# A change to a kernel

A Trainium2 kernel in Tile for eight cores. Each change is traced through the code before it is run; then its result is given, and at the end why.

## The inputs

From the reference program:

~~~python
kernel_name = 'mk_hybrid_d1_jaxref_r8_59172a'
~~~

The reference program's inputs, by name, type and shape, before any split over the cores:

~~~text
L0_attn_a_x: bfloat16 [8, 512, 128]
L0_attn_a_Wq: bfloat16 [128, 128]
L0_attn_a_bq: bfloat16 [128]
L0_attn_a_Wk: bfloat16 [128, 128]
L0_attn_a_bk: bfloat16 [128]
L0_attn_a_Wv: bfloat16 [128, 128]
L0_attn_a_bv: bfloat16 [128]
L0_attn_a_Wo: bfloat16 [128, 128]
L0_attn_a_bo: bfloat16 [128]
L0_attn_a_rel_emb: bfloat16 [32, 16]
L0_attn_b_Wq: bfloat16 [128, 128]
L0_attn_b_bq: bfloat16 [128]
L0_attn_b_Wk: bfloat16 [128, 128]
L0_attn_b_bk: bfloat16 [128]
L0_attn_b_Wv: bfloat16 [128, 128]
L0_attn_b_bv: bfloat16 [128]
L0_attn_b_Wp: bfloat16 [128, 128]
L0_attn_b_bp: bfloat16 [128]
L0_ffn_gate_w: bfloat16 [128, 8]
L0_ffn_gate_b: bfloat16 [8]
L0_ffn_w1: bfloat16 [8, 128, 512]
L0_ffn_b1: bfloat16 [8, 512]
L0_ffn_w2: bfloat16 [8, 512, 128]
L0_ffn_b2: bfloat16 [8, 128]
L0_ffn_ws1: bfloat16 [128, 512]
L0_ffn_bs1: bfloat16 [512]
L0_ffn_ws2: bfloat16 [512, 128]
L0_ffn_bs2: bfloat16 [128]
~~~

## The kernel

This version passes the check below.

~~~python
import math
import ml_dtypes
import numpy as np
from concourse import bass, mybir
AF = mybir.ActivationFunctionType
ALU = mybir.AluOpType
AX = mybir.AxisListType
F32 = mybir.dt.float32
BF16 = mybir.dt.bfloat16
P = 128
NB = 4
H = 16
EPS = 1e-5
MASK = -30000.0
SHIFT = 76.0
SCALE = 8 ** (-0.5)
SUM_MIN = math.exp(-60.0)
BIAS_MAX = 12.0
SUM_MAX = 1e37
def input_shard_spec():
    return {"L0_attn_a_x": (("core_a", "core_b", "hbm"), None, None)}
def _consts():
    bf = ml_dtypes.bfloat16
    ident = np.eye(P, dtype=np.float32)
    e = np.zeros((P, 512), np.float32)
    for g in range(4):
        for j in range(4):
            for dd in range(8):
                e[(4 * g + j) * 8 + dd, g * 128 + j * 32 + 1 + dd] = 1.0
                e[(4 * g + j) * 8 + dd, g * 128 + j * 32 + 9 + dd] = -1.0
    r = np.arange(P)
    maskr = np.where(r[:, None] + r[None, :] >= 127, 0.0, MASK)
    hm = (r[:, None] // 32 == np.arange(4)[None, :]).astype(np.float32)
    rows = np.stack([r % 32 == 17, r % 32 == 0], axis=1).astype(np.float32)
    c1 = np.concatenate([ident, e, ident[:, ::-1]], axis=1).astype(bf)
    c2 = np.concatenate([hm, rows, maskr, -ident, -2 * ident], axis=1).astype(bf)
    n = np.arange(384) - 127
    npos = np.maximum(n, 0)
    large = 16 + (
        np.log(np.maximum(npos, 1).astype(np.float32) / np.float32(16))
        / np.float32(math.log(8.0))
        * np.float32(16)
    ).astype(np.int32)
    large = np.minimum(large, 31)
    bucket = np.where(npos < 16, npos, large)
    oh = np.zeros((33, 384 + 512), np.float32)
    oh[bucket, np.arange(384)] += 1.0
    oh[31, 0:384] -= 1.0
    oh[32, 0:384] = np.where(n >= 0, 0.0, MASK)
    for g in range(4):
        for j in range(4):
            oh[4 * g + j, 384 + g * 128 + 32 * j + 17] = 1.0
    return c1, c2, oh.astype(bf)
def kernel(tc, ins, outs):
    nc = tc.nc
    out = outs[0]
    I = {k.replace("L0_", ""): v for k, v in ins.items()}
    c1_np, c2_np, oh_np = _consts()
    c1_d = nc.inline_tensor(c1_np, name="c1_const")
    c2_d = nc.inline_tensor(c2_np, name="c2_const")
    oh_d = nc.inline_tensor(oh_np, name="oh_const")
    fd = nc.dram_tensor("bias_scratch", [16, 384], BF16)
    fx = nc.dram_tensor("bias_exp_scratch", [16, 384], BF16)
    from contextlib import ExitStack
    with ExitStack() as st:
        cp = st.enter_context(tc.sbuf_pool(name="cpool", bufs=1))
        wk = st.enter_context(tc.sbuf_pool(name="wk", bufs=3))
        xp = st.enter_context(tc.sbuf_pool(name="xp", bufs=5))
        ptp = st.enter_context(tc.sbuf_pool(name="ptp", bufs=2))
        big = st.enter_context(tc.psum_pool(name="big", bufs=2))
        fpool = st.enter_context(tc.psum_pool(name="fpool", bufs=2))
        bpool = st.enter_context(tc.psum_pool(name="bpool", bufs=2))
        def fr():
            return fpool.tile([P, 512], F32, tag="fr", name="fr")
        def bk():
            return bpool.tile([P, 512], F32, tag="bk", name="bk")
        main = ExitStack()
        main.enter_context(tc.block(schedule_with_timeline_sim=True))
        x_sb = cp.tile([P, NB, P], BF16, name="x_sb")
        nc.sync.dma_start(out=x_sb[:], in_=I["attn_a_x"][:, :, :].rearrange("o (b p) d -> p (o b) d", p=P))
        rel = cp.tile([33, 16], BF16, name="rel")
        nc.sync.dma_start(out=rel[0:32, :], in_=I["attn_a_rel_emb"][:, :])
        oh = cp.tile([33, 896], BF16, name="oh")
        nc.sync.dma_start(out=oh[:], in_=oh_d[:, :])
        wa = cp.tile([P, 4, P], BF16, name="wa")
        bqc = cp.tile([P, 2], BF16, name="bqc")
        nc.sync.dma_start(out=wa[:, 1, :], in_=I["attn_a_Wk"][:, :])
        c1 = cp.tile([P, 768], BF16, name="c1")
        nc.sync.dma_start(out=c1[:], in_=c1_d[:, :])
        nc.sync.dma_start(out=wa[:, 0, :], in_=I["attn_a_Wq"][:, :])
        c2 = cp.tile([P, 390], BF16, name="c2")
        nc.sync.dma_start(out=c2[:], in_=c2_d[:, :])
        nc.sync.dma_start(out=bqc[:, 0:1], in_=I["attn_a_bq"][:].unsqueeze(1))
        nc.sync.dma_start(out=wa[:, 2, :], in_=I["attn_a_Wv"][:, :])
        ident = c1[:, 0:P]
        flip = c1[:, 640:768]
        hm = c2[:, 0:4]
        row17 = c2[:, 4:5]
        row0 = c2[:, 5:6]
        maskr = c2[:, 6:134]
        nid1 = c2[:, 134:262]
        nid2 = c2[:, 262:390]
        bvc = cp.tile([P, 2], BF16, name="bvc")
        bo = cp.tile([1, 2, P], BF16, name="bo")
        nhalf = cp.tile([P, 1], F32, name="nhalf")
        nc.gpsimd.memset(nhalf[:], -0.5)
        nc.vector.memset(rel[32:33, :], 0.5 / SCALE)
        ones = cp.tile([1, P], BF16, name="ones")
        nc.vector.memset(ones[:], 1.0)
        onesc = cp.tile([P, 1], BF16, name="onesc")
        nc.vector.memset(onesc[:], 1.0)
        junk = cp.tile([1, 8], F32, name="junk")
        nc.vector.memset(junk[:], 0.0)
        nc.scalar.activation(out=junk[:], in_=junk[:], func=AF.Exp)
        zero = cp.tile([P, 1], BF16, name="zero")
        nc.vector.memset(zero[:], 0.0)
        qbd = [cp.tile([P, 4, 4, P], BF16, name=f"qbd{i}") for i in range(NB)]
        for i in (3,):
            nc.scalar.copy(out=qbd[i][:].rearrange("p g j q -> p (g j q)"), in_=zero[:].to_broadcast([P, 2048]))
        xn0 = [xp.tile([P, P], BF16, tag="xn", name="xn") for b in range(NB)]
        mv4 = cp.tile([P, NB, 2], F32, name="mv4")
        def first_norm():
            for b in range(NB):
                stt = wk.tile([P, 6], F32, tag="stt", name="stt")
                nc.vector.bn_stats(out=stt[:], in_=x_sb[:, b, :])
                nc.vector.bn_aggr(out=mv4[:, b, :], in_=stt[:])
            ve4 = cp.tile([P, NB], F32, name="ve4")
            rs4 = cp.tile([P, NB], F32, name="rs4")
            ve = nc.vector.tensor_scalar(out=ve4[:].unsqueeze(2), in0=mv4[:, :, 1:2], scalar1=EPS, scalar2=None, op0=ALU.add)
            for h in (slice(0, 2), slice(2, 4)):
                pw = nc.gpsimd.tensor_tensor(out=rs4[:, h], in0=ve4[:, h], in1=nhalf[:].to_broadcast([P, 2]), op=ALU.pow)
            for b in range(NB):
                nc.vector.tensor_scalar(
                    out=xn0[b][:], in0=x_sb[:, b, :], scalar1=mv4[:, b, 0:1], scalar2=rs4[:, b : b + 1], op0=ALU.subtract, op1=ALU.mult
                )
            return ve, pw
        nc.gpsimd.memset(qbd[0][:], 0.0)
        ve, pw = first_norm()
        ps = bk()
        nc.tensor.matmul(ps[0:16, 0:384], rel[:], oh[:, 0:384], start=True, stop=True)
        fe = cp.tile([16, 384], BF16, name="fe")
        nc.scalar.mul(fe[:], ps[0:16, 0:384], 2.0 * SCALE)
        nc.sync.dma_start(out=fd[:, :], in_=fe[:])
        fex = cp.tile([16, 384], BF16, name="fex")
        nc.scalar.activation(out=fex[:], in_=ps[0:16, 0:384], func=AF.Exp, scale=SCALE)
        tb = cp.tile([P, H, 2, P], BF16, name="tb")
        base = fd[:, :]
        for hh in range(2):
            src = bass.AP(base.tensor, hh * 8 * 384, [[1, P], [384, 8], [1, 2 * P]])
            nc.sync.dma_start(out=tb[:, 8 * hh : 8 * hh + 8, :, :].rearrange("p h t q -> p h (t q)"), in_=src)
        nc.sync.dma_start(out=fx[:, :], in_=fex[:])
        etb = cp.tile([P, H, P], BF16, name="etb")
        src = bass.AP(fx[:, :].tensor, P, [[1, P], [384, H], [1, P]])
        nc.sync.dma_start(out=etb[:], in_=src)
        nc.sync.dma_start(out=wa[:, 3, :], in_=I["attn_a_Wo"][:, :])
        with tc.issue_after(ve.ins):
            bmx = cp.tile([16, 1], F32, name="bmx")
            nc.vector.reduce_max(out=bmx[:], in_=ps[0:16, 0:384], axis=AX.X)
            cvec = cp.tile([16, 1], BF16, name="cvec")
            nc.vector.tensor_scalar(
                out=cvec[:], in0=bmx[:], scalar1=2.0 * SCALE, scalar2=-2.0 * SHIFT, op0=ALU.mult, op1=ALU.add
            )
            bok = cp.tile([16, 1], F32, name="bok")
            nc.vector.tensor_scalar(out=bok[:], in0=bmx[:], scalar1=BIAS_MAX / SCALE, scalar2=None, op0=ALU.is_le)
        kb_ = cp.tile([P, 2, 4], F32, name="kb_")
        qbias = cp.tile([P, 2, 2, 4], F32, name="qbias")
        ps = bk()
        for g in range(4):
            nc.tensor.matmul(ps[:, g : g + 1], oh[0:16, 384 + g * P : 384 + g * P + P], cvec[:], start=True, stop=True)
        nc.vector.tensor_tensor(out=kb_[:, 0, :], in0=ps[:, 0:4], in1=row0.to_broadcast([P, 4]), op=ALU.add)
        def q_bias(l):
            ps = bk()
            for g in range(4):
                nc.tensor.matmul(ps[:, g : g + 1], c1[:, P + g * P : 2 * P + g * P], bqc[:, l : l + 1], start=True, stop=True)
            nc.vector.tensor_copy(out=qbias[:, l, 1, :], in_=ps[:, 0:4])
            nc.vector.tensor_tensor(out=qbias[:, l, 0, :], in0=ps[:, 0:4], in1=row17.to_broadcast([P, 4]), op=ALU.add)
        wqk = cp.tile([P, 2, 2, 512], BF16, name="wqk")
        wv = cp.tile([P, 2, P], BF16, name="wv")
        wo = cp.tile([P, 2, P], BF16, name="wo")
        def keep_warm(mm, n):
            with tc.issue_after(mm.ins):
                ps = bk()
                for _ in range(n):
                    nc.tensor.matmul(ps[:, 0:P], ident, c1[:, 0:P], start=True, stop=True)
        for i in (1, 0):
            ps = fr()
            mm = nc.tensor.matmul(ps[:], wa[:, i, :], c1[:, P:640], start=True, stop=True)
            nc.scalar.copy(out=wqk[:, 0, i, :], in_=ps[:])
        ps = fr()
        nc.tensor.matmul(ps[:, 0:P], wa[:, 2, :], ident, start=True, stop=True)
        nc.scalar.copy(out=wv[:, 0, :], in_=ps[:, 0:P])
        q_bias(0)
        vaug = []
        for l in range(2):
            row = []
            for b in range(NB):
                v = cp.tile([P, H, 9], BF16, name=f"vaug{l}{b}")
                nc.vector.memset(v[:, :, 8:9], 1.0)
                row.append(v)
            vaug.append(row)
        kbd = []
        for l in range(2):
            t = cp.tile([P, 4, 4, NB], BF16, name=f"kbd{l}")
            nc.vector.memset(t[:], 0.0)
            kbd.append(t)
        bm = []
        for i in range(2):
            t = cp.tile([P, 4, P], BF16, name=f"bm{i}")
            nc.vector.memset(t[:], 0.0)
            bm.append(t)
        nc.vector.memset(qbd[1][:], 0.0)
        with tc.issue_after(pw.ins):
            nc.gpsimd.memset(qbd[2][:], 0.0)
        chk = cp.tile([P, 2, NB, H], F32, name="chk")
        w1 = cp.tile([P, 9, 512], BF16, name="w1")
        w1b = cp.tile([P, 9, 512], BF16, name="w1b")
        gw = cp.tile([P, 2, 8], BF16, name="gw")
        w2 = cp.tile([P, 9, 4, P], BF16, name="w2")
        b2 = cp.tile([P, P], BF16, name="b2")
        wb = cp.tile([P, 4, P], BF16, name="wb")
        w1a = cp.tile([P, 9, 512], BF16, name="w1a")
        gf = cp.tile([P, 8], F32, name="gf")
        gh = cp.tile([P, 8], BF16, name="gh")
        gl = cp.tile([P, 8], BF16, name="gl")
        bvf = cp.tile([P, 2], F32, name="bvf")
        xnm, cpad = [], []
        def later_loads():
            nc.sync.dma_start(out=bvc[:, 0:1], in_=I["attn_a_bv"][:].unsqueeze(1))
            nc.sync.dma_start(out=bo[:, 0, :], in_=I["attn_a_bo"][:].unsqueeze(0))
            nc.sync.dma_start(out=bvc[:, 1:2], in_=I["attn_b_bv"][:].unsqueeze(1))
            nc.sync.dma_start(out=bo[:, 1, :], in_=I["attn_b_bp"][:].unsqueeze(0))
            nc.sync.dma_start(out=bqc[:, 1:2], in_=I["attn_b_bq"][:].unsqueeze(1))
            N = P - 1
            nc.gpsimd.memset(w1b[96:P, :, :], 0.0)
            nc.gpsimd.memset(gw[96:P, 1, :], 0.0)
            nc.sync.dma_start(out=w1[0:N, 8, :], in_=I["ffn_ws1"][0:N, :])
            nc.sync.dma_start(out=w1[N:P, 8, :], in_=I["ffn_bs1"][:].unsqueeze(0))
            nc.sync.dma_start(out=w1b[0:N, 8, :], in_=I["ffn_ws1"][N, :].partition_broadcast(N))
            nc.sync.dma_start(out=w1[0:N, 0:8, :], in_=I["ffn_w1"][:, 0:N, :].rearrange("e d h -> d e h"))
            nc.sync.dma_start(out=w1[N:P, 0:8, :], in_=I["ffn_b1"][:, :].unsqueeze(0))
            nc.sync.dma_start(out=w1b[0:N, 0:8, :], in_=I["ffn_w1"][:, N, :].partition_broadcast(N))
            nc.sync.dma_start(out=gw[0:N, 0, :], in_=I["ffn_gate_w"][0:N, :])
            nc.sync.dma_start(out=gw[N:P, 0, :], in_=I["ffn_gate_b"][:].unsqueeze(0))
            nc.sync.dma_start(out=gw[0:N, 1, :], in_=I["ffn_gate_w"][N, :].partition_broadcast(N))
            nc.sync.dma_start(out=w2[:, 8, :, :], in_=I["ffn_ws2"][:, :].rearrange("(p c) d -> p c d", c=4))
            nc.sync.dma_start(out=w2[:, 0:8, :, :], in_=I["ffn_w2"][:, :, :].rearrange("e (p c) d -> p e c d", c=4))
            nc.gpsimd.memset(b2[:], 0.0)
            nc.sync.dma_start(out=b2[0:8, :], in_=I["ffn_b2"][:, :])
            nc.sync.dma_start(out=b2[8:9, :], in_=I["ffn_bs2"][:].unsqueeze(0))
            for i, w in enumerate(["Wq", "Wk", "Wv", "Wp"]):
                nc.sync.dma_start(out=wb[:, i, :], in_=I["attn_b_" + w][:, :])
            for b in range(NB):
                t = cp.tile([P, P], BF16, name=f"xnm{b}")
                nc.gpsimd.memset(t[:, 127:128], 1.0)
                xnm.append(t)
            for b in range(NB):
                t = cp.tile([P, P], BF16, name=f"cpad{b}")
                nc.gpsimd.memset(t[:], 0.0)
                nc.gpsimd.memset(t[:, 8:9], 1.0)
                cpad.append(t)
        def gate_weights():
            nc.gpsimd.tensor_tensor(out=gf[:], in0=gw[:, 0, :], in1=gw[:, 1, :], op=ALU.subtract)
            nc.gpsimd.tensor_copy(out=gh[:], in_=gf[:])
            nc.gpsimd.tensor_tensor(out=gl[:], in0=gf[:], in1=gh[:], op=ALU.subtract)
        def expert_weights(es):
            for e in es:
                nc.vector.tensor_tensor(out=w1a[:, e, :], in0=w1[:, e, :], in1=w1b[:, e, :], op=ALU.subtract)
        def layer_b_weights():
            nc.gpsimd.memset(wqk[:, 1, :, :], 0.0)
            for i in range(2):
                dst = wqk[:, 1, i, :].rearrange("p (h c) -> p h c", c=32)
                src = wb[:, i, :].rearrange("p (h c) -> p h c", c=8)
                nc.gpsimd.tensor_copy(out=dst[:, :, 1:9], in_=src)
                nc.gpsimd.tensor_scalar(out=dst[:, :, 9:17], in0=src, scalar1=-1.0, scalar2=None, op0=ALU.mult)
            nc.gpsimd.tensor_copy(out=wv[:, 1, :], in_=wb[:, 2, :])
            nc.gpsimd.tensor_copy(out=wo[:, 1, :], in_=wb[:, 3, :])
            q_bias(1)
            nc.vector.tensor_copy(out=kb_[:, 1, :], in_=row0.to_broadcast([P, 4]))
            nc.vector.scalar_tensor_tensor(
                out=kb_[:, 1, :], in0=row17.to_broadcast([P, 4]), scalar=-2.0 * SHIFT, in1=kb_[:, 1, :], op0=ALU.mult, op1=ALU.add
            )
        def layernorm(x_ap, out_ap, width):
            stt = wk.tile([P, 6], F32, tag="stt", name="stt")
            nc.vector.bn_stats(out=stt[:], in_=x_ap)
            mv = wk.tile([P, 2], F32, tag="mv", name="mv")
            nc.vector.bn_aggr(out=mv[:], in_=stt[:])
            ve = wk.tile([P, 1], F32, tag="ve", name="ve")
            nc.vector.tensor_scalar(out=ve[:], in0=mv[:, 1:2], scalar1=EPS, scalar2=None, op0=ALU.add)
            rs = wk.tile([P, 1], F32, tag="rs", name="rs")
            ins = nc.gpsimd.tensor_tensor(out=rs[:], in0=ve[:], in1=nhalf[:], op=ALU.pow)
            nc.vector.tensor_scalar(
                out=out_ap, in0=x_ap[:, 0:width], scalar1=mv[:, 0:1], scalar2=rs[:], op0=ALU.subtract, op1=ALU.mult
            )
            return ins
        def transpose_to(dst, src, pool, tag, perm=None, add=None, act=False):
            pt = pool.tile([P, P], BF16, tag=tag, name="tp")
            nc.tensor.transpose(pt[:], src, ident if perm is None else perm)
            if act:
                nc.scalar.copy(out=dst, in_=pt[:])
            elif add is None:
                nc.vector.tensor_copy(out=dst, in_=pt[:])
            else:
                nc.vector.tensor_scalar(out=dst, in0=pt[:], scalar1=add, scalar2=None, op0=ALU.add)
        class Attention:
            def __init__(self, l, xs, xouts, exact):
                self.l, self.xs, self.xouts, self.exact = l, xs, xouts, exact
                self.xn, self.xnT, self.kT, self.qT, self.qp, self.qd, self.pts = {}, {}, {}, {}, {}, {}, {}
            def is_exact(self, qb):
                return self.exact or (self.l == 0 and qb == 0)
            def ln(self, qb):
                self.xn[qb] = xp.tile([P, P], BF16, tag="xn", name="xn")
                return layernorm(self.xs[qb], self.xn[qb][:], P)
            def kv(self, qb, act=False, pool=None):
                l = self.l
                xnT = self.xnT[qb] = xp.tile([P, P], BF16, tag="xnT", name="xnT")
                pool, tag = (fpool, "fr") if pool is None else pool
                transpose_to(xnT[:], self.xn[qb][:], pool, tag, flip, act=act)
            def kv2(self, qb, act=False, vact=False, ps=None, ps2=None, values=True):
                l, xnT = self.l, self.xnT[qb]
                ps = fr() if ps is None else ps
                for g in range(4):
                    nc.tensor.matmul(ps[:, g * P : (g + 1) * P], wqk[:, l, 1, g * P : (g + 1) * P], xnT[:], start=True, stop=True)
                kT = self.kT[qb] = cp.tile([P, 4, P], BF16, name=f"kT{qb}", tag=f"kT{l}{qb}")
                self.add_rows(kT, ps, kb_[:, l, :], act)
                if values:
                    self.v(qb, vact, ps2)
                if not self.exact:
                    ks = wk.tile([P, 4, 1], BF16, tag="ks", name="ks")
                    nc.vector.reduce_max(out=ks[:], in_=kT[:], axis=AX.X)
                    nc.vector.tensor_tensor(
                        out=kbd[l][:, :, :, qb : qb + 1],
                        in0=ks[:].unsqueeze(2).to_broadcast([P, 4, 4, 1]),
                        in1=hm.unsqueeze(1).unsqueeze(3).to_broadcast([P, 4, 4, 1]),
                        op=ALU.mult,
                    )
            def v(self, qb, act=False, ps=None):
                ps = fr() if ps is None else ps
                nc.tensor.matmul(ps[:, 0:P], self.xnT[qb][:], wv[:, self.l, :], start=True, stop=True)
                (nc.scalar.copy if act else nc.vector.tensor_copy)(
                    out=vaug[self.l][qb][:, :, 0:8], in_=ps[:, 0:P].rearrange("p (h c) -> p h c", c=8)
                )
            def add_rows(self, out, ps, rows, act):
                if act:
                    for g in range(4):
                        nc.scalar.activation(
                            out=out[:, g, :], in_=ps[:, g * P : (g + 1) * P], func=AF.Identity, bias=rows[:, g : g + 1]
                        )
                else:
                    nc.vector.tensor_tensor(
                        out=out[:],
                        in0=ps[:].rearrange("p (g q) -> p g q", g=4),
                        in1=rows.unsqueeze(2).to_broadcast([P, 4, P]),
                        op=ALU.add,
                    )
            def by_head(self, qb, qT, act=False):
                qd = self.qd[qb]
                done = []
                for j in range(4):
                    rows = slice(32 * j, 32 * j + 32)
                    if act and j == 2:
                        nc.scalar.copy(out=qd[rows, :, j, :], in_=qT[rows, :, :])
                        continue
                    eng = nc.vector if j < 2 and (self.l == 0 or qb == 3) else nc.gpsimd
                    done.append(eng.tensor_copy(out=qd[rows, :, j, :], in_=qT[rows, :, :]))
                return done[1], done[-1]
            def q(self, qb, act=False, pq=None):
                l, nk, exact = self.l, qb + 1, self.is_exact(qb)
                xnT = self.xnT[qb]
                pq = fr() if pq is None else pq
                for g in range(4):
                    mm = nc.tensor.matmul(
                        pq[:, g * P : (g + 1) * P], wqk[:, l, 0, g * P : (g + 1) * P], xnT[:, ::-1], start=True, stop=True
                    )
                qT = self.qT[qb] = wk.tile([P, 4, P], BF16, tag="qT", name="qT")
                self.add_rows(qT, pq, qbias[:, l, 1 if exact else 0, :], act)
                if not exact:
                    qp = self.qp[qb] = wk.tile([P, 4, P], BF16, tag="qp", name="qp")
                    nc.vector.tensor_scalar(out=qp[:], in0=qT[:], scalar1=0.0, scalar2=None, op0=ALU.max)
                return mm
            def q2(self, qb):
                l, nk, exact, qT = self.l, qb + 1, self.is_exact(qb), self.qT[qb]
                qd = self.qd[qb] = qbd[qb]
                bmt = bm[qb % 2]
                bmv = bmt[:].rearrange("p g (j c) -> p g j c", c=32)
                if exact:
                    self.by_head(qb, qT)
                    um = wk.tile([P, 4, 4, NB], BF16, tag="um", name="um")
                    for g in range(4):
                        for kb in range(nk):
                            bp = bk()
                            adds = self.band(g, kb, qb, True)
                            if adds is not None:
                                nc.tensor.matmul(bp[:], ident, adds, start=True, stop=False)
                            for j in range(4):
                                nc.tensor.matmul(
                                    bp[:, j * P : (j + 1) * P],
                                    qd[:, g, j, :],
                                    self.kT[kb][:, g, :],
                                    start=adds is None,
                                    stop=adds is None or j == 3,
                                )
                            nc.vector.reduce_max(
                                out=um[:, g, :, kb : kb + 1], in_=bp[:].rearrange("p (j k) -> p j k", j=4), axis=AX.X
                            )
                    nc.vector.reduce_max(out=bmv[:, :, :, 0:1], in_=um[:, :, :, 0:nk], axis=AX.X)
                else:
                    qp = self.qp[qb]
                    pb = fr()
                    pbv = pb[:, 0:64].rearrange("p (g j s) -> p g j s", g=4, j=4)
                    for g in range(4):
                        mm = nc.tensor.matmul(pb[:, g * 16 : g * 16 + 16], qp[:, g, :], kbd[l][:, g, :, :], start=True, stop=True)
                    nc.vector.reduce_max(out=bmv[:, :, :, 0:1], in_=pbv[:, :, :, 0:nk], axis=AX.X)
                    return mm
            def q3(self, qb, act=False):
                exact, qT, bmt = self.is_exact(qb), self.qT[qb], bm[qb % 2]
                pn = fr()
                for g in range(4):
                    nc.tensor.matmul(pn[:, g * P : (g + 1) * P], bmt[:, g, :], nid1 if exact else nid2, start=True, stop=True)
                nc.vector.tensor_tensor(out=qT[:], in0=pn[:].rearrange("p (g q) -> p g q", g=4), in1=qT[:], op=ALU.add)
                return self.by_head(qb, qT, act)
            def fronts(self, *qbs):
                for step in (self.ln, self.kv, self.kv2, self.q, self.q2, self.q3):
                    for qb in qbs:
                        step(qb)
            def pairs(self, qb):
                us = [(g, kb) for g in range(4) for kb in range(qb + 1)]
                if self.l == 0 and qb == 1:
                    us.sort(key=lambda u: u[1])
                return [us[i : i + 2] for i in range(0, len(us), 2)]
            def band(self, g, kb, qb, adds):
                if self.l == 0:
                    return tb[:, 4 * g : 4 * g + 4, qb - kb, :] if kb == qb or (adds and kb == qb - 1) else None
                return maskr.unsqueeze(1).to_broadcast([P, 4, P]) if adds and kb == qb else None
            def score(self, qb):
                l = self.l
                qd = self.qd[qb]
                self.pts[qb] = {}
                for i, units in enumerate(self.pairs(qb)):
                    bp = big.tile([P, 2, 512], F32, tag="big", name="st")
                    for u, (g, kb) in enumerate(units):
                        adds = self.band(g, kb, qb, self.exact)
                        if adds is not None:
                            nc.tensor.matmul(bp[:, u, :], ident, adds, start=True, stop=False)
                        nc.tensor.matmul(bp[:, u, :], self.kT[kb][:, g, :], qd[:, g, :, :], start=adds is None, stop=True)
                    pt = ptp.tile([P, 2, 4, P], BF16, tag=f"pt{i}", name=f"pt{i}")
                    nc.scalar.activation(
                        out=pt[:].rearrange("p u j q -> p u (j q)"), in_=bp[:], func=AF.Exp, scale=0.5 if l == 0 else 0.5 * SCALE
                    )
                    for u, (g, kb) in enumerate(units):
                        self.pts[qb][(g, kb)] = pt[:, u, :, :]
                        if l == 0 and not self.exact and kb == qb - 1:
                            nc.gpsimd.tensor_tensor(
                                out=pt[:, u, :, :], in0=pt[:, u, :, :], in1=etb[:, 4 * g : 4 * g + 4, :], op=ALU.mult
                            )
                        if l == 1 and not self.exact and kb == qb:
                            nc.gpsimd.affine_select(
                                out=pt[:, u, :, :],
                                in_=pt[:, u, :, :],
                                pattern=[[0, 4], [1, P]],
                                compare_op=ALU.is_ge,
                                fill=0.0,
                                base=-127,
                                channel_multiplier=1,
                            )
            def back(self, qb):
                l, nk = self.l, qb + 1
                po = bk()
                for g in range(4):
                    for j in range(4):
                        h = 4 * g + j
                        for kb in range(nk):
                            nc.tensor.matmul(
                                po[:, h * 9 : h * 9 + 9],
                                self.pts[qb][(g, kb)][:, j, :],
                                vaug[l][kb][:, h, :],
                                start=kb == 0,
                                stop=kb == qb,
                            )
                pov = po[:, 0:144].rearrange("p (h c) -> p h c", c=9)
                sums = chk[:, l, qb, :].unsqueeze(2)
                nc.vector.tensor_scalar(out=sums, in0=pov[:, :, 8:9], scalar1=1e-30, scalar2=None, op0=ALU.max)
                rc = wk.tile([P, H, 1], F32, tag="rc", name="rc")
                nc.vector.reciprocal(out=rc[:], in_=sums)
                ao = wk.tile([P, P], BF16, tag="ao", name="ao")
                nc.vector.tensor_tensor(
                    out=ao[:].rearrange("p (h c) -> p h c", c=8), in0=pov[:, :, 0:8], in1=rc[:].to_broadcast([P, H, 8]), op=ALU.mult
                )
                aoT = wk.tile([P, P], BF16, tag="aoT", name="aoT")
                transpose_to(aoT[:], ao[:], bpool, "bk", add=bvf[:, l : l + 1])
                py = bk()
                nc.tensor.matmul(py[:, 0:P], ones, bo[:, l, :], start=True, stop=False)
                nc.tensor.matmul(py[:, 0:P], aoT[:], wo[:, l, :], start=False, stop=True)
                nc.vector.tensor_tensor(out=self.xouts[qb], in0=py[:, 0:P], in1=self.xs[qb], op=ALU.add)
        class Moe:
            PAIRS = [(0, 1), (2, 3), (4, 5), (6, 7), (8,)]
            def __init__(self, b, xs, xouts):
                self.b, self.x, self.xout = b, xs[b], xouts[b]
            def front(self):
                b = self.b
                self.xnT = xnT = wk.tile([P, P], BF16, tag="xnTm", name="xnTm")
                layernorm(self.x, xnm[b][:, 0:127], 127)
                transpose_to(xnT[:], xnm[b][:], fpool, "fr")
                pl = fr()
                nc.tensor.matmul(pl[:, 0:8], xnT[:], gh[:], start=True, stop=False)
                nc.tensor.matmul(pl[:, 0:8], xnT[:], gl[:], start=False, stop=True)
                lg = wk.tile([P, 8], F32, tag="lg", name="lg")
                nc.vector.tensor_copy(out=lg[:], in_=pl[:, 0:8])
                mx = wk.tile([P, 8], F32, tag="mx", name="mx")
                nc.vector.max(out=mx[:], in_=lg[:])
                d = wk.tile([P, 1], F32, tag="d", name="d")
                nc.vector.tensor_tensor(out=d[:], in0=mx[:, 0:1], in1=mx[:, 1:2], op=ALU.subtract)
                v = wk.tile([P, 8], F32, tag="v", name="v")
                nc.vector.tensor_scalar(out=v[:], in0=lg[:], scalar1=mx[:, 1:2], scalar2=0.5, op0=ALU.is_ge, op1=ALU.mult)
                u = wk.tile([P, 8], F32, tag="u", name="u")
                nc.vector.scalar_tensor_tensor(
                    out=u[:], in0=lg[:], scalar=mx[:, 0:1], in1=v[:], op0=ALU.is_ge, op1=ALU.subtract
                )
                self.route = u, v, d
                self.acc = self.x
                self.todo = []
            def gates(self):
                b = self.b
                u, v, d = self.route
                th = wk.tile([P, 1], F32, tag="th", name="th")
                nc.scalar.activation(out=th[:], in_=d[:], func=AF.Tanh, scale=0.5)
                c = self.c = wk.tile([P, 8], F32, tag="c", name="c")
                nc.vector.scalar_tensor_tensor(out=c[:], in0=u[:], scalar=th[:], in1=v[:], op0=ALU.mult, op1=ALU.add)
            def bias(self):
                b = self.b
                nc.vector.tensor_copy(out=cpad[b][:, 0:8], in_=self.c[:])
                cT = self.cT = wk.tile([P, P], BF16, tag="cT", name="cT")
                transpose_to(cT[:], cpad[b][:], fpool, "fr")
            def experts(self, i):
                es = self.PAIRS[i]
                n = len(es)
                hp = big.tile([P, 2, 4, P], F32, tag="big", name="hp")
                for k, e in enumerate(es):
                    for ch in range(4):
                        nc.tensor.matmul(hp[:, k, ch, :], w1a[:, e, ch::4], self.xnT[:], start=True, stop=True)
                hs = wk.tile([P, 2, 4, P], BF16, tag="hs", name="hs")
                nc.scalar.activation(out=hs[:, 0:n, :, :], in_=hp[:, 0:n, :, :], func=AF.Gelu)
                if i == 0:
                    self.gates()
                if i == 2:
                    self.bias()
                self.todo.append((es, hs))
                if i > 0:
                    self.second()
                if i == 4:
                    self.second()
            def second(self):
                es, hs = self.todo.pop(0)
                py = bk()
                for k, e in enumerate(es):
                    o = py[:, k * P : (k + 1) * P]
                    for ch in range(4):
                        nc.tensor.matmul(o, hs[:, k, ch, :], w2[:, e, ch, :], start=ch == 0, stop=(ch == 3 and e != 8))
                    if e == 8:
                        nc.tensor.matmul(o, self.cT[:], b2[:], start=False, stop=True)
                for k, e in enumerate(es):
                    o = py[:, k * P : (k + 1) * P]
                    if e == 8:
                        nc.vector.tensor_tensor(out=self.xout, in0=o, in1=self.acc, op=ALU.add)
                    else:
                        acc = wk.tile([P, P], F32, tag="acc", name="acc")
                        nc.vector.scalar_tensor_tensor(
                            out=acc[:], in0=o, scalar=self.c[:, e : e + 1], in1=self.acc, op0=ALU.mult, op1=ALU.add
                        )
                        self.acc = acc[:]
        xs0 = [x_sb[:, b, :] for b in range(NB)]
        def blocks(name):
            ts = [cp.tile([P, P], F32, name=f"{name}{b}") for b in range(NB)]
            return [t[:] for t in ts]
        x1, x2, x3 = blocks("x1_"), blocks("x2_"), blocks("x3_")
        PIECES = [(0, 1), (2,), (3,)]
        mine = [cp.tile([P, len(bs) * P + (2 if i == 0 else 0)], BF16, name=f"mine{i}") for i, bs in enumerate(PIECES)]
        every = [cp.tile([P, 8, len(bs) * P + (2 if i == 0 else 0)], BF16, name=f"every{i}") for i, bs in enumerate(PIECES)]
        xo = [mine[i][:, k * P : (k + 1) * P] for i, bs in enumerate(PIECES) for k in range(len(bs))]
        flag = cp.tile([1, 1], mybir.dt.int32, name="flag")
        def check():
            flat = chk[:].rearrange("p l b h -> p (l b h)")
            lo = wk.tile([P, 1], F32, tag="lo", name="lo")
            hi = wk.tile([P, 1], F32, tag="hi", name="hi")
            nc.vector.tensor_reduce(out=lo[:], in_=flat, axis=AX.X, op=ALU.min)
            nc.vector.tensor_reduce(out=hi[:], in_=flat, axis=AX.X, op=ALU.max)
            nc.vector.tensor_scalar(out=hi[:], in0=hi[:], scalar1=SUM_MAX, scalar2=None, op0=ALU.is_le)
            nc.vector.scalar_tensor_tensor(out=lo[:], in0=lo[:], scalar=SUM_MIN, in1=hi[:], op0=ALU.is_ge, op1=ALU.mult)
            nc.vector.tensor_tensor(out=lo[0:16, :], in0=lo[0:16, :], in1=bok[:], op=ALU.mult)
            nc.vector.tensor_scalar(
                out=mine[0][:, 2 * P : 2 * P + 2], in0=lo[:].to_broadcast([P, 2]), scalar1=1.0, scalar2=None, op0=ALU.is_lt
            )
        def read_flag():
            bad = wk.tile([P, 1], F32, tag="bad", name="bad")
            nc.vector.reduce_max(out=bad[:], in_=every[0][:, :, 2 * P : 2 * P + 1], axis=AX.XY)
            badb = wk.tile([P, 1], BF16, tag="badb", name="badb")
            nc.vector.tensor_copy(out=badb[:], in_=bad[:])
            ps = bk()
            nc.tensor.matmul(ps[0:1, 0:1], badb[:], onesc[:], start=True, stop=True)
            nc.vector.tensor_copy(out=flag[:], in_=ps[0:1, 0:1])
        def gather(i):
            with tc.collective(replica_groups=[list(range(8))], shared_outs=[every[i][:]], sems=1) as cc:
                (recv,) = cc.sems
                inc = cc.remote_dma_broadcast_einops(every[i][:], mine[i][:], remote_sem=recv, repeat="R p f -> S p R f")
                cc.wait_inc(recv, inc, acquire=[every[i][:]])
            for k, b in enumerate(PIECES[i]):
                nc.sync.dma_start(
                    out=out[:, b * P : (b + 1) * P, :].rearrange("r p d -> p r d"), in_=every[i][:, :, k * P : (k + 1) * P]
                )
        def body(exact, first):
            A = Attention(0, xs0, x1, exact)
            M = [Moe(b, x1, x2) for b in range(NB)]
            B = Attention(1, x2, x3, exact)
            N = [Moe(b, x3, xo) for b in range(NB)]
            if first:
                A.xn = dict(enumerate(xn0))
                with tc.issue_after(pw.ins):
                    later_loads()
            else:
                for qb in range(NB):
                    A.ln(qb)
            A.kv(0, True)
            A.kv(1, True)
            t0 = big.tile([P, 2, 512], F32, tag="big", name="t0")
            t1 = big.tile([P, 2, 512], F32, tag="big", name="t1")
            A.kv2(0, False, True, t0[:, 0, :], fr())
            A.kv2(1, True, True, t1[:, 0, :], fr())
            mm = A.q(1, True, bk())
            A.kv(2, False, (bpool, "bk"))
            A.kv2(2, False, False, t0[:, 1, :], values=False)
            mm = A.q(2, True, t1[:, 1, :])
            if first:
                keep_warm(mm, 24)
            mm = A.q2(1)
            dv, pl = A.q3(1, act=True)
            if first:
                with tc.issue_after(dv.ins):
                    nc.vector.tensor_copy(out=bvf[:], in_=bvc[:])
                    ps = bk()
                    nc.tensor.matmul(ps[:, 0:P], wa[:, 3, :], ident, start=True, stop=True)
                    nc.vector.tensor_copy(out=wo[:, 0, :], in_=ps[:, 0:P])
            A.q2(2)
            A.score(1)
            A.q3(2)
            A.v(2)
            A.score(2)
            A.kv(3)
            A.kv2(3)
            A.q(3)
            A.q2(3)
            A.q3(3)
            A.back(1)
            A.q(0)
            A.score(3)
            A.q2(0)
            dv, pl = A.q3(0)
            A.back(2)
            A.score(0)
            if first:
                with tc.issue_after(dv.ins), tc.issue_after(pl.ins):
                    gate_weights()
                    expert_weights([0, 1, 2, 3])
                    layer_b_weights()
            M[1].front()
            A.back(3)
            A.back(0)
            M[1].experts(0)
            M[0].front()
            for i in range(1, 5):
                if first and 0 < i < 4:
                    with tc.issue_after(dv.ins):
                        expert_weights(Moe.PAIRS[i + 1])
                M[1].experts(i)
            M[0].experts(0)
            B.ln(1)
            M[0].experts(1)
            B.kv(1)
            B.kv2(1)
            M[2].front()
            M[0].experts(2)
            B.q(1)
            M[0].experts(3)
            M[0].experts(4)
            M[2].experts(0)
            B.ln(0)
            M[2].experts(1)
            B.kv(0)
            B.kv2(0)
            M[3].front()
            M[2].experts(2)
            B.q(0)
            M[2].experts(3)
            B.q2(0)
            B.q2(1)
            M[2].experts(4)
            B.q3(0)
            B.q3(1)
            M[3].experts(0)
            B.ln(2)
            M[3].experts(1)
            B.kv(2)
            B.kv2(2)
            M[3].experts(2)
            B.q(2)
            M[3].experts(3)
            B.q2(2)
            M[3].experts(4)
            B.q3(2)
            B.fronts(3)
            B.score(0)
            B.score(1)
            B.back(0)
            B.score(2)
            B.back(1)
            N[0].front()
            B.score(3)
            B.back(2)
            N[0].experts(0)
            B.back(3)
            if not exact:
                check()
            N[1].front()
            for b in range(NB):
                for i in range(0 if b else 1, 5):
                    N[b].experts(i)
                    if i == 1 and b + 2 < NB:
                        N[b + 2].front()
                if b:
                    gather(b - 1)
                if b == 1 and not exact:
                    read_flag()
        engines = {mybir.EngineType.Activation, mybir.EngineType.SP}
        with tc.manual_schedule(engines=engines):
            body(False, True)
        main.close()
        redo = nc.values_load(flag[0:1, 0:1], min_val=0, max_val=P)
        with tc.If(redo > 0):
            with tc.manual_schedule(engines=engines):
                body(True, False)
~~~

## The check

Each version is built for the chip and then run in the instruction-level simulator with its race detector on. The run must end, and the outputs must be finite and agree with the reference within bounds. A version can fail by a data race, a semaphore race, a deadlock, NaN or inf, wrong values, a read of memory that it has not written, or a refusal by the build. The simulator fills memory that was never written with NaN and refuses most reads of bytes that still belong to an earlier tile. Tile gives a tile its slot at its first write; tiles of one tag take their slots in the order in which the code first writes them, while other ready work may be reordered; a deadlock over slots is found when the kernel is built.

## Change 1, to the kernel above

~~~diff
--- before.py
+++ after.py
@@ -279,7 +279,7 @@
             nc.vector.scalar_tensor_tensor(
                 out=kb_[:, 1, :], in0=row17.to_broadcast([P, 4]), scalar=-2.0 * SHIFT, in1=kb_[:, 1, :], op0=ALU.mult, op1=ALU.add
             )
-        def layernorm(x_ap, out_ap, width):
+        def layernorm(x_ap, out_ap, width, eng=None):
             stt = wk.tile([P, 6], F32, tag="stt", name="stt")
             nc.vector.bn_stats(out=stt[:], in_=x_ap)
             mv = wk.tile([P, 2], F32, tag="mv", name="mv")
@@ -288,7 +288,7 @@
             nc.vector.tensor_scalar(out=ve[:], in0=mv[:, 1:2], scalar1=EPS, scalar2=None, op0=ALU.add)
             rs = wk.tile([P, 1], F32, tag="rs", name="rs")
             ins = nc.gpsimd.tensor_tensor(out=rs[:], in0=ve[:], in1=nhalf[:], op=ALU.pow)
-            nc.vector.tensor_scalar(
+            (eng or nc.vector).tensor_scalar(
                 out=out_ap, in0=x_ap[:, 0:width], scalar1=mv[:, 0:1], scalar2=rs[:], op0=ALU.subtract, op1=ALU.mult
             )
             return ins
@@ -309,7 +309,9 @@
                 return self.exact or (self.l == 0 and qb == 0)
             def ln(self, qb):
                 self.xn[qb] = xp.tile([P, P], BF16, tag="xn", name="xn")
-                return layernorm(self.xs[qb], self.xn[qb][:], P)
+                return layernorm(self.xs[qb], self.xn[qb][:], P, nc.gpsimd if self.spare(qb) else None)
+            def spare(self, qb):
+                return self.l == 1 and qb < 2
             def kv(self, qb, act=False, pool=None):
                 l = self.l
                 xnT = self.xnT[qb] = xp.tile([P, P], BF16, tag="xnT", name="xnT")
@@ -360,9 +362,10 @@
                     if act and j == 2:
                         nc.scalar.copy(out=qd[rows, :, j, :], in_=qT[rows, :, :])
                         continue
-                    eng = nc.vector if j < 2 and (self.l == 0 or qb == 3) else nc.gpsimd
+                    dve = (4, 2, 2, 2)[qb] if self.l == 0 else (0, 0, 4, 2)[qb]
+                    eng = nc.vector if j < dve else nc.gpsimd
                     done.append(eng.tensor_copy(out=qd[rows, :, j, :], in_=qT[rows, :, :]))
-                return done[1], done[-1]
+                return done[0], done[-1]
             def q(self, qb, act=False, pq=None):
                 l, nk, exact = self.l, qb + 1, self.is_exact(qb)
                 xnT = self.xnT[qb]
@@ -449,7 +452,7 @@
                     for u, (g, kb) in enumerate(units):
                         self.pts[qb][(g, kb)] = pt[:, u, :, :]
                         if l == 0 and not self.exact and kb == qb - 1:
-                            nc.gpsimd.tensor_tensor(
+                            (nc.vector if g % 2 else nc.gpsimd).tensor_tensor(
                                 out=pt[:, u, :, :], in0=pt[:, u, :, :], in1=etb[:, 4 * g : 4 * g + 4, :], op=ALU.mult
                             )
                         if l == 1 and not self.exact and kb == qb:
@@ -530,7 +533,7 @@
                 nc.vector.tensor_copy(out=cpad[b][:, 0:8], in_=self.c[:])
                 cT = self.cT = wk.tile([P, P], BF16, tag="cT", name="cT")
                 transpose_to(cT[:], cpad[b][:], fpool, "fr")
-            def experts(self, i):
+            def experts(self, i, ps=None):
                 es = self.PAIRS[i]
                 n = len(es)
                 hp = big.tile([P, 2, 4, P], F32, tag="big", name="hp")
@@ -545,12 +548,12 @@
                     self.bias()
                 self.todo.append((es, hs))
                 if i > 0:
-                    self.second()
+                    self.second(ps)
                 if i == 4:
-                    self.second()
-            def second(self):
+                    self.second(ps)
+            def second(self, ps=None):
                 es, hs = self.todo.pop(0)
-                py = bk()
+                py = (ps or bk)()
                 for k, e in enumerate(es):
                     o = py[:, k * P : (k + 1) * P]
                     for ch in range(4):
@@ -647,45 +650,47 @@
             A.kv2(3)
             A.q(3)
             A.q2(3)
-            A.q3(3)
+            _, g3 = A.q3(3)
             A.back(1)
             A.q(0)
             A.score(3)
             A.q2(0)
+            A.back(2)
             dv, pl = A.q3(0)
-            A.back(2)
+            if first:
+                with tc.issue_after(g3.ins):
+                    gate_weights()
+            M[1].front()
             A.score(0)
+            A.back(3)
             if first:
                 with tc.issue_after(dv.ins), tc.issue_after(pl.ins):
-                    gate_weights()
                     expert_weights([0, 1, 2, 3])
+            A.back(0)
+            if first:
+                with tc.issue_after(dv.ins), tc.issue_after(pl.ins):
+                    expert_weights([4, 5, 6, 7, 8])
                     layer_b_weights()
-            M[1].front()
-            A.back(3)
-            A.back(0)
-            M[1].experts(0)
+            M[1].experts(0, fr)
             M[0].front()
+            M[2].front()
             for i in range(1, 5):
-                if first and 0 < i < 4:
-                    with tc.issue_after(dv.ins):
-                        expert_weights(Moe.PAIRS[i + 1])
-                M[1].experts(i)
+                M[1].experts(i, fr)
             M[0].experts(0)
             B.ln(1)
             M[0].experts(1)
             B.kv(1)
             B.kv2(1)
-            M[2].front()
             M[0].experts(2)
             B.q(1)
             M[0].experts(3)
             M[0].experts(4)
             M[2].experts(0)
             B.ln(0)
+            M[3].front()
             M[2].experts(1)
             B.kv(0)
             B.kv2(0)
-            M[3].front()
             M[2].experts(2)
             B.q(0)
             M[2].experts(3)
@@ -693,9 +698,9 @@
             B.q2(1)
             M[2].experts(4)
             B.q3(0)
-            B.q3(1)
             M[3].experts(0)
             B.ln(2)
+            B.q3(1)
             M[3].experts(1)
             B.kv(2)
             B.kv2(2)
~~~

### Trace

1. The diff, in order.
   - `layernorm` gains `eng`, which selects the engine of the last `tensor_scalar` (tiles `mv`, `rs`, output `xn`).
   - `Attention.ln` passes `nc.gpsimd` when `spare(qb)` holds, that is for l=1 and qb 0 or 1.
   - `by_head` takes its split from a table, and returns `done[0]` where it returned `done[1]`.
   - `score` puts odd-g multiplies by `etb` on VectorE.
   - `experts`/`second` take a PSUM tile function; M[1] uses `fr`.
   - In `body`, `back(2)`, `gate_weights`, `M[1].front`, `back(3)`, `back(0)`, `expert_weights`, `layer_b_weights`, `M[2].front`, `M[3].front` and `B.q3(1)` change places.

2. Layernorm on GpSimd. The operands are `x_ap` = x2[0] or x2[1], [P,128] F32 in `cpool`; `mv[:, 0:1]` and `rs[:]`, both F32 [P,1] from `wk`; and `xn`, BF16 in `xp`. Is any of them in PSUM, which the Trainium skill's PSUM page forbids to GpSimd? None is. `rs` is written by the preceding GpSimd `pow`. Core k reads partitions 16k to 16k+15 of it and wrote the same ones, and Tile supplies the wait on the recorded dependency in any case. The subtract and multiply are the same arithmetic, with the same BF16 output. In the bodies, `B.ln(1)` follows `M[1].experts(4)`, whose second `second` writes x2[1]; `B.ln(0)` follows `M[0].experts(4)`, which writes x2[0]. The source bytes exist.

3. Slots of `xn` (5). First writes run xn0[0..3], B.ln(1), B.ln(0), B.ln(2), B.ln(3). B.ln(1) takes the fifth slot; B.ln(0) takes one freed when A's `kv` transposed it. That order of `ln` calls is unchanged. `mv` and `rs` have 3 slots and are now held until GpSimd reads them. Could that reader need a later layernorm? It needs only x2 and its own statistics, so it releases.

4. `by_head` table. For l=0, qb=0 gives 4, so j=0..3 all go to VectorE; qb 1..3 give 2. For l=1, qb 0 and 1 give 0, qb=2 gives 4, qb=3 gives 2. Copies start at partitions 0, 32, 64, 96, 32 rows each, SBUF to SBUF with source and destination on the same rows. Each j is still copied once, and the zero blocks of `qbd` are not touched. With `act=True` in `q3(1)`, j=2 goes to ScalarE and `done` holds j=0, 1, 3, so `done[0]` is a VectorE copy and `done[-1]` a GpSimd one.

5. The returned instructions. `dv, pl = A.q3(0)` now yields two VectorE copies, j=0 and j=3. Does `issue_after(pl.ins)` then lose an order that correctness needs? The edge is NoSync and only delays VectorE instructions. The GpSimd writes in `layer_b_weights` to `wqk[:, 1]`, `wv[:, 1]`, `wo[:, 1]` are ordered with their readers by tracked dependencies, and `wb` comes from loads traced in `later_loads`. `_, g3 = A.q3(3)` gives j=3 at dve=2, a GpSimd copy, and every instruction of `gate_weights` is on GpSimd. All the edges go from earlier to later code, so they form no cycle.

6. The split multiply. `pt[:, u]` and `etb[:, 4g:4g+4]` are both BF16 [P,4,128] in SBUF. Do the two inputs start in different quadrants, the hang named by the Trainium skill's VectorE page? Both start at partition 0. The write precedes `back(qb)` in code and the result is the same product.

7. PSUM for M[1]. `M[1].experts(0, fr)` calls no `second`. At i=1 it takes one `fr`; at i=2 `bias` takes one for the transpose, released after the copy to `cT`, then `second` takes one; at i=3 one; at i=4 two. With 2 slots, each waits only for a VectorE read of an earlier tile: the `acc` multiply-add, or the final add to `xout`. None of those reads needs a later `fr` tile. `(ps or bk)()` calls the function itself, so a fresh tile results. A tile is one bank, columns 0 to 255 at most, and group k=0 ends before the `start` of k=1. e=8 uses `cT` from i=2.

8. Reordered attention. `q2(0)` writes `bm[0]`, `back(2)` does not touch `bm`, `q3(0)` reads it. Tag `pt0` with 2 slots is written by score(1), (2), (3), (0). Score(3) needs `back(1)` and score(0) needs `back(2)`; both calls still stand earlier in the code. B.score(0) needs `back(3)` and B.score(1) needs `back(0)`, also earlier. The `bk` tiles of `back(2)` precede `pn` in `fr`, with no mutual wait.

9. Weights before readers. `gh` and `gl` are written by `gate_weights` before `M[1].front` reads them. `w1a`: 0..3, then 4..8, nine entries, all before `M[1].experts(0)`; the removed loop supplied (4,5), (6,7), (8), so none is missing. `q_bias(1)` and `kb_[:, 1]` now come after `back(0)` but before `B.kv2(1)`. In the second body `first` is False and these tiles persist from the first.

10. Moe fronts. The order is M[1], M[0], M[2], M[3]; `M[1].front` needs x1[1] from `back(1)`, M[2] needs x1[2] from `back(2)`, and M[0] needs x1[0] from `back(0)`; all stand earlier. `xnTm` has 3 slots: M[1], M[0], M[2] fill them and M[3] takes M[1]'s. Its last reader is `M[1].experts(4)`, and `M[3].front` stands after `M[2].experts(0)`. `u`, `v`, `d` of M[1] are read in `gates` at i=0, earlier still. `c` and `cT` are first written during the experts, in the same order. Three live routes fit exactly, with no fourth while M[1] is live.

11. `B.q3(1)` moves past `M[3].experts(0)` and `B.ln(2)`. It needs `bm[1]` from `B.q2(1)`; the next writer of `bm[1]` is `B.q2(3)`, later. `qT` in 3 slots runs A 1, 2, 3, 0, then B 1, 0, 2, 3: `B.q(2)` takes A's last-but-one tile and `B.q(3)` takes one of B's, already read. ScalarE order under `manual_schedule` follows the code: score(0) Exp depends on `q3(0)`, and the Gelu of `M[1].experts(0)` comes afterwards. Neither waits for a later activation.

12. Weighing. No place yields an unordered access, an unwritten byte or a slot cycle. The riskiest new access is the reuse of `xnTm` and the route tiles with three fronts open; it closes because `M[1].experts(i, fr)` runs to i=4 before `M[3].front()`. A smaller doubt is GpSimd `tensor_scalar` with two pointer scalars, whose operands are F32 in SBUF. The forecast is a pass.

Verdict before the run: it passes the check (chance of passing: 88 in 100).

### Result

The version passed the check.

## Why change 1 passed

A near version read memory that it had not written, or went out of bounds:

~~~text
concourse.bass_interp.WorkerFailure: Worker process crashed during simulation: 1 (exit code 1), 2 (exit code 1), 3 (exit code 1), 4 (exit code 1), 5 (exit code 1), 6 (exit code 1), 7 (exit code 1), 8 (exit code 1)
Worker 1 raised RuntimeError: Attempt to read data for sbuf tensor gh_260 (id: 68) accessed memory that's uninitialized
(The other workers' errors are in this exception's `raised`, and on stderr.)
~~~

From that version to this one:

~~~diff
--- before.py
+++ after.py
@@ -651,5 +651,5 @@
             A.q(3)
             A.q2(3)
-            A.q3(3)
+            _, g3 = A.q3(3)
             A.back(1)
             A.q(0)
@@ -658,4 +658,7 @@
             A.back(2)
             dv, pl = A.q3(0)
+            if first:
+                with tc.issue_after(g3.ins):
+                    gate_weights()
             M[1].front()
             A.score(0)
@@ -663,5 +666,4 @@
             if first:
                 with tc.issue_after(dv.ins), tc.issue_after(pl.ins):
-                    gate_weights()
                     expert_weights([0, 1, 2, 3])
             A.back(0)
~~~

The change brings `M[1].front()` ahead of `A.score(0)`; it already stood ahead of `A.back(3)`. Its router matmuls, `nc.tensor.matmul(pl[:, 0:8], xnT[:], gh[:], start=True, stop=False)` and the one on `gl[:]`, read tiles that only `gate_weights()` writes. Tile orders a read after the writes traced before it in the code, so a writer placed later gives the read nothing to wait for.

In the near version `gate_weights()` stood after `A.back(3)`, below `M[1].front()`. Its run stops with "sbuf tensor gh_260 (id: 68) accessed memory that's uninitialized". The message names the tile but not the reader; `M[1].front()` is the only reader printed above the write, so it is very likely the one.

This version calls `gate_weights()` directly above `M[1].front()`, under `tc.issue_after(g3.ins)`. With qb=3 in layer 0 the table gives 2, so `done[-1]` is the GpSimd copy of j=3, on the same engine as all three instructions of `gate_weights()`. That edge only places them in the queue; the call's position in the code makes the read follow the write.

In the passing kernel before the change, `gate_weights()` likewise stood above `M[1].front()`. The rule comes from the check's text, the message and the code order.

The trace in hindsight. The forecast was right. Step 9 decided it: `gh` and `gl` are written "before `M[1].front` reads them".

Step 11 is false in "`B.q(2)` takes A's last-but-one tile": over three slots A 1, 2, 3, 0, B 1, 0, 2, it takes the slot of A.q(0), A's last. Step 10 is false in "Three live routes": M[1]'s is read in `M[1].experts(0, fr)` before `M[0].front()`, so at most two are live; three holds for `xnTm`. Step 7's list, "the `acc` multiply-add, or the final add", is wrong: the i=1 tile waits for M[2].front's `xnT` copy, `bias` for its `lg` copy, the i=3 tile for the copy to `cT`, and none for the final add.

The build and run settle step 12's doubt over GpSimd `tensor_scalar` for the simulator; on the chip it is not run.

To carry over. When a block that reads prepared weights is moved earlier, check that the call writing them still stands above it in the code; an `issue_after` edge places instructions and does not supply a missing writer.
